# A change to a kernel

A Trainium2 kernel in raw Bass for eight cores. Each change is traced through the code before it is run; then its result is given, and at the end why.

## The inputs

From the reference program:

~~~python
kernel_name = 'mk_prb_d1_jaxref_1024_9a9a9c'
def setup_inputs(seed: int = 0):
    np.random.seed(seed)
    _w = jnp.asarray
    def _L0_attn_setup():
        import jax, jax.numpy as jnp
        import numpy as np
        DIM = 1024
        NUM_HEADS = 16
        HEAD_DIM = DIM // NUM_HEADS
        SCALE = HEAD_DIM ** (-0.5)
        WINDOW = 256
        EXT = WINDOW // 2
        B, N = (4, 4096)
        def _local_attention(x, w_qkv, b_qkv, w_proj, b_proj):
            b, n, c = x.shape
            h, hd, w, e = (NUM_HEADS, HEAD_DIM, WINDOW, EXT)
            g = n // w
            kw_len = w + 2 * e
            qkv = (x @ w_qkv.T + b_qkv).reshape(b, n, 3, h, hd).transpose(2, 0, 3, 1, 4)
            q, k, v = (qkv[0], qkv[1], qkv[2])
            qw = q.reshape(b, h, g, w, hd)
            kp = jnp.pad(k, ((0, 0), (0, 0), (e, e), (0, 0)))
            vp = jnp.pad(v, ((0, 0), (0, 0), (e, e), (0, 0)))
            idx = jnp.arange(g)[:, None] * w + jnp.arange(kw_len)[None, :]
            kw = kp[:, :, idx]
            vw = vp[:, :, idx]
            dots = jnp.einsum('bhgqd,bhgkd->bhgqk', qw, kw) * SCALE
            pos = idx - e
            valid = (pos >= 0) & (pos < n)
            dots = jnp.where(valid[None, None, :, None, :], dots, -jnp.inf)
            attn = jax.nn.softmax(dots, axis=-1)
            out = jnp.einsum('bhgqk,bhgkd->bhgqd', attn, vw)
            out = out.reshape(b, h, n, hd).transpose(0, 2, 1, 3).reshape(b, n, c)
            return out @ w_proj.T + b_proj
        key = jax.random.key(seed)
        ks = jax.random.split(key, 5)
        x = jax.random.normal(ks[0], (B, N, DIM), dtype=jnp.float32)
        w_qkv = jax.random.normal(ks[1], (3 * DIM, DIM), dtype=jnp.float32) * 0.02
        b_qkv = jnp.zeros((3 * DIM,), dtype=jnp.float32)
        w_proj = jax.random.normal(ks[2], (DIM, DIM), dtype=jnp.float32) * 0.02
        b_proj = jnp.zeros((DIM,), dtype=jnp.float32)
        return {'x': x, 'w_qkv': w_qkv, 'b_qkv': b_qkv, 'w_proj': w_proj, 'b_proj': b_proj}
    _L0_attn_in = _L0_attn_setup()
    def _L0_ffn_setup():
        import jax, jax.numpy as jnp
        import numpy as np
        E, TOP_K, D, H = (8, 2, 1024, 2048)
        B, S = (2, 2048)
        key = jax.random.key(seed)
        ks = jax.random.split(key, 10)
        s = 0.02
        return {'x': jax.random.normal(ks[0], (B, S, D), dtype=jnp.float32), 'gate_w': jax.random.normal(ks[1], (E, D), dtype=jnp.float32) * s, 'gate_b': jnp.zeros((E,), dtype=jnp.float32), 'w0': jax.random.normal(ks[2], (E, H, D), dtype=jnp.float32) * s, 'b0': jnp.zeros((E, H), dtype=jnp.float32), 'w1': jax.random.normal(ks[3], (E, H, D), dtype=jnp.float32) * s, 'b1': jnp.zeros((E, H), dtype=jnp.float32), 'w2': jax.random.normal(ks[4], (E, D, H), dtype=jnp.float32) * s, 'b2': jnp.zeros((E, D), dtype=jnp.float32)}
    _L0_ffn_in = _L0_ffn_setup()
    _d = {
        "L0_attn_x": _L0_attn_in["x"],
        "L0_attn_w_qkv": _L0_attn_in["w_qkv"],
        "L0_attn_b_qkv": _L0_attn_in["b_qkv"],
        "L0_attn_w_proj": _L0_attn_in["w_proj"],
        "L0_attn_b_proj": _L0_attn_in["b_proj"],
        "L0_ffn_gate_w": _L0_ffn_in["gate_w"],
        "L0_ffn_gate_b": _L0_ffn_in["gate_b"],
        "L0_ffn_w0": _L0_ffn_in["w0"],
        "L0_ffn_b0": _L0_ffn_in["b0"],
        "L0_ffn_w1": _L0_ffn_in["w1"],
        "L0_ffn_b1": _L0_ffn_in["b1"],
        "L0_ffn_w2": _L0_ffn_in["w2"],
        "L0_ffn_b2": _L0_ffn_in["b2"],
    }
    _x0 = _d["L0_attn_x"]
    _d["L0_attn_x"] = jax.random.normal(jax.random.fold_in(jax.random.key(seed), 1), (8, 2048, 1024), dtype=_x0.dtype)
    del _x0
    return _d
~~~

## The kernel

This version passes the check below. Parts that the changes do not touch are left out, as marked.

~~~python
import numpy as np
from contextlib import ExitStack
import concourse.bass as bass
import concourse.mybir as mybir
from concourse.bass_utils import run_bass_kernel_spmd
F32 = mybir.dt.float32
BF16 = mybir.dt.bfloat16
I32 = mybir.dt.int32
U8 = mybir.dt.uint8
AF = mybir.ActivationFunctionType
ALU = mybir.AluOpType
AX = mybir.AxisListType.X
D = 1024
T = 2048
NT = 16
NP = 8
NW = 8
NE = 8
HF = 2048
NB = 39
NB1 = NB + 1
FAR = 4096
EXP_SHIFT = -10.0
KB = 1024
NCF = 128 + 128 + 64 + 16 + 8 + 8 + 1
def klist(w):
    return [kt for kt in range(2 * w - 1, 2 * w + 3) if 0 <= kt < NT]
def halves(w):
    kl = klist(w)
    return [kl[0:2], kl[2:]]
def build_order():
    o = [("LS", 0), ("LN", 0), ("LS", 1), ("LN", 1)]
    for t in range(8):
        o.append(("XT", t))
        if t + 2 < 8:
            o += [("LS", t + 2), ("LN", t + 2)]
        o.append(("V", t, 0))
    o.append(("GS",))
    for t in range(8):
# ... lines 40 to 42 left out
    fill = {u: [] for u in range(64)}
# ... lines 44 to 46 left out
            fill[p].append(("LT", p - 1))
    for i in range(4):
        fill[2 * i + 1] += [("QK", 1, i, 0), ("QK", 1, i, 1)]
        fill[i] += [("LS", 8 + i), ("LN", 8 + i)]
        fill[1 + i] += [("XT", 8 + i)]
        fill[5 + i] += [("LS", 12 + i)]
    for i in range(4):
        fill[8 + i] += [("QK", 1, 4 + i, 0), ("QK", 1, 4 + i, 1)]
    fill[8] = [("LT", 7)] + fill[8] + [("RT1",), ("V", 8, 0)]
# ... lines 56 to 62 left out
    for p in range(8):
        fill[16 + p] += [("QK", 2, p, 0), ("QK", 2, p, 1)]
        fill[32 + p] += [("QK", 3, p, 0), ("QK", 3, p, 1)]
    fill[16] += [("RT3",)]
    for i in range(4):
        fill[18 + i] += [("LN", 12 + i)]
        fill[19 + i] += [("XT", 12 + i)]
# ... lines 70 to 93 left out
ORDER = build_order()
GUSE = {}
GEV = []
# ... lines 97 to 101 left out
GCNT = [sum(1 for x in GEV[:i + 1] if x == GEV[i]) for i in range(len(GEV))]
def build_program():
    nc = bass.Bass("TRN2", target_bir_lowering=False)
    x_in = nc.dram_tensor("x", [T, D], F32, kind="ExternalInput")
    xTc_in = nc.dram_tensor("xTc", [8 * 128, 2048], F32, kind="ExternalInput")
    wv_in = nc.dram_tensor("wv", [2 * 128, 4096], F32, kind="ExternalInput")
    wqk_in = nc.dram_tensor("wqk", [8 * 128, 2048], F32, kind="ExternalInput")
    wp_in = nc.dram_tensor("wp", [128, 8192], F32, kind="ExternalInput")
    wa_in = [nc.dram_tensor(f"wa{n}", [NE * 128, 8192], F32, kind="ExternalInput") for n in range(4)]
    wb_in = [nc.dram_tensor(f"wb{n}", [NE * 128, 4096], F32, kind="ExternalInput") for n in range(4)]
    b2p_in = nc.dram_tensor("b2p", [9, D], F32, kind="ExternalInput")
    bv_in = nc.dram_tensor("bv", [D], F32, kind="ExternalInput")
    bt_in = nc.dram_tensor("bt", [128, 1024], F32, kind="ExternalInput")
    cf_in = nc.dram_tensor("cf", [128, NCF], F32, kind="ExternalInput")
    out_hbm = nc.dram_tensor("out", [T + 128, D], F32, kind="ExternalOutput")
    xn_hbm = nc.dram_tensor("xn_scratch", [T, D], BF16)
    stack = ExitStack()
    USABLE = 206 * KB
    arena = nc.alloc_sbuf_tensor("arena", [128, USABLE], U8)
    base = nc.lookup_mloc(arena).addr
    def sb(name, shape, dtype, off):
        return nc.alloc_sbuf_tensor_at(name, shape, dtype, offset=base + off)
    OTH = 152 * KB
    pos = [OTH]
    def perm(name, shape, dtype):
        n = int(np.prod(shape[1:])) * (2 if dtype == BF16 else 4)
        t = sb(name, shape, dtype, pos[0])
        pos[0] += (n + 31) // 32 * 32
        return t
# ... lines 131 to 138 left out
    id_bf = perm("id_bf", [128, 128], BF16)
# ... lines 140 to 149 left out
    CBO = pos[0]
    cb = [sb(f"cb{i}", [128, 128], F32, CBO + i * 512) for i in range(2)]
    F = sb("F", [128, 32 * 5], F32, CBO)
# ... lines 153 to 156 left out
    wv = [sb(f"wv{h}", [128, 8 * 512], BF16, 32 * KB + h * 8 * KB) for h in range(2)]
    xnT = [sb(f"xnT{i}", [128, 8 * 512], BF16, 48 * KB + i * 8 * KB) for i in range(2)]
    XSO = [64 * KB, 68 * KB, 144 * KB, 148 * KB]
    xs = [sb(f"xs{i}", [128, D], F32, XSO[i]) for i in range(4)]
    qr = [sb(f"qr{i}", [128, NP * 512], BF16, 72 * KB + i * 8 * KB) for i in range(2)]
    kr = [sb(f"kr{i}", [128, NP * 512], BF16, 88 * KB + i * 8 * KB) for i in range(2)]
    vr = [sb(f"vr{i}", [128, D], BF16, 104 * KB + i * 2 * KB) for i in range(12)]
    xTc = [sb(f"xTc{i}", [128, 8 * 256], F32, 128 * KB + i * 8 * KB) for i in range(2)]
    wp = sb("wp", [128, 8 * D], BF16, 128 * KB)
    xnr = [sb(f"xnr{i}", [128, D], BF16, OTH + 6 * KB + i * 2 * KB) for i in range(2)]
    bvb = sb("bvb", [128, D], F32, OTH + 10 * KB)
    ABO = OTH + 14 * KB
    lgT = [sb(f"lgT{i}", [8, 256], F32, ABO + 3072 + i * KB) for i in range(2)]
    RT = [sb(f"rt{i}", [128, 128], F32, ABO + i * 512) for i in range(10)]
# ... lines 171 to 174 left out
    ohb = sb("ohb", [128, 8 * 195], BF16, ABO + 2 * KB)
    exps = [sb(f"exp{i}", [128, 1024], BF16, OTH + 19 * KB + 512 + i * 2 * KB) for i in range(4)]
    ob = [sb(f"ob{i}", [128, D], F32, OTH + 27 * KB + 512 + i * 4 * KB) for i in range(2)]
    gwT = sb("gwT9", [9, T], BF16, OTH + 35 * KB + 512)
    b2p = sb("b2p", [9, D], BF16, OTH + 39 * KB + 512)
    rc = [sb(f"rc{i}", [128, 256], F32, OTH + 41 * KB + 512 + i * KB) for i in range(2)]
    aot = [sb(f"aot{i}", [128, NP * 256], BF16, OTH + 43 * KB + 512 + i * 4 * KB) for i in range(2)]
    SMO = OTH + 51 * KB + 512
    smp = [SMO]
    def small(name, shape, dtype):
        n = int(np.prod(shape[1:])) * (2 if dtype == BF16 else 4)
        t = sb(name, shape, dtype, smp[0])
        smp[0] += (n + 31) // 32 * 32
        return t
    st6 = small("st6", [128, 12], F32)
    mv = small("mv", [128, 2 * NT], F32)
    rs = small("rs", [128, NT], F32)
    nb_ = small("nb", [128, NT], F32)
    nw = small("nw", [128, 2], F32)
    g_sb = small("g_sb", [128, 8], F32)
    t16 = [small(f"t16{i}", [128, 16], F32) for i in range(5)]
    ones_f = small("ones_f", [128, 128], F32)
    e8 = [small(f"e8{i}", [128, 8], F32) for i in range(5)]
    t32 = [small(f"t32{i}", [128, 32], F32) for i in range(2)]
    thr = small("thr", [128, 16], F32)
    lraw = small("lraw", [128, 128], F32)
    tls = sb("tls", [128, 195], F32, OTH + 51 * KB + 512 + 1344)
    assert smp[0] <= OTH + 54 * KB, smp[0] - OTH
    D0A, D1A = base, base + 72 * KB
    wex = sb("wex", [128, 64 * KB], BF16, 0)
# ... lines 205 to 221 left out
    ps01 = nc.alloc_psum_tensor("ps01", [128, 1024], F32)
    ps23 = nc.alloc_psum_tensor("ps23", [128, 1024], F32)
    psav = [nc.alloc_psum_tensor(f"psav{i}", [128, 512], F32) for i in range(2)]
    psg = [nc.alloc_psum_tensor(f"psg{i}", [128, 512], F32) for i in range(2)]
# ... lines 226 to 228 left out
    def sem(name):
        return stack.enter_context(nc.semaphore(name))
    d_cf = sem("d_cf")
    d_bvb = sem("d_bvb")
    d_x = [sem(f"d_x{i}") for i in range(4)]
    d_xn = [sem(f"d_xn{i}") for i in range(2)]
    d_xT = [sem(f"d_xT{i}") for i in range(2)]
    d_xres = [sem(f"d_xres{i}") for i in range(2)]
    d_o = [sem(f"d_o{i}") for i in range(2)]
    d_bt = sem("d_bt")
    d_wv = [sem(f"d_wv{i}") for i in range(2)]
    d_qk = [sem(f"d_qk{i}") for i in range(NP)]
# ... lines 241 to 248 left out
    s_av = sem("s_av")
# ... lines 250 to 255 left out
    s_st = sem("s_st")
    s_gd = sem("s_gd")
# ... lines 258 to 272 left out
    NH = 4 * NB
    def ghead(t, it):
        i = GUSE[it]
        if i >= 2:
            t.wait_ge(s_gd if GEV[i - 2] == "D" else s_ga, GCNT[i - 2])
        return psg[i % 2]
    def gbank(it):
        return psg[GUSE[it] % 2]
    def nhalf(u, h):
        return 2 * u + h
    def xnslice(t, k):
        c = t // 4
        o = k * 512 + (t % 4) * 128
        return xnT[c % 2][:, o:o + 128]
    def pe_program(t):
        for it in ORDER:
            n = it[0]
            if n == "XT":
# ... lines 291 to 294 left out
                t.wait_ge(s_ln, ti + 1)
                for k in range(8):
                    m = t.transpose(ps[:].bitcast(BF16)[:, k * 128:(k + 1) * 128],
                                    xnr[ti % 2][:, k * 128:(k + 1) * 128], id_bf[:])
                m.then_inc(s_g, 1)
            elif n == "V":
                ti, h = it[1:]
# ... lines 302 to 435 left out
        def dyn(off):
            r = tr[nr[0] % 4]
            nr[0] += 1
            t.reg_add(r, rp, off)
            v = bass.RuntimeValue.of_register_unchecked(r, min_val=base, max_val=base + 128 * KB - 1024,
                                                        guaranteed_mod_val=0, out_of_modulus=2)
            return a8[:, bass.ds(v - base, 1024)].bitcast(BF16)
# ... lines 443 to 458 left out
        def t_step(s):
            t.wait_ge(s_act, s + 1)
            if s >= 1:
                t.wait_ge(s_at, s)
            for j in range(4):
                m = t.transpose(psg[0][:].bitcast(BF16)[:, j * 128:(j + 1) * 128],
                                act[s % 2][:, j * 128:(j + 1) * 128], id_bf[:])
            m.then_inc(s_t, 1)
        def h_step(s, which):
            b, nn = divmod(s, 4)
            dst = (ph1 if which == 0 else ph0)[s % 2]
            for k in range(8):
                o = which * 8192 + k * 1024
                if nn == 0:
                    rhs = sa0[:, o // 2:o // 2 + 512]
                else:
                    rhs = dyn(16 * KB * (nn - 1) + o)
                m = t.matmul(dst, xTb[b % 2][:, k * 128:(k + 1) * 128], rhs, start=k == 0, stop=k == 7)
            return m
# ... lines 478 to 513 left out
    def dve_program(v):
# ... lines 515 to 523 left out
        def te(ap):
            return ap.rearrange("p (t e) -> p t e", e=8)
        def be(ap, n=NT):
            return ap[:, :, None].broadcast_to([128, n, 8])
        def bt_(ap):
            return ap[:, None, :].broadcast_to([128, NT, 8])
        def col(ap):
            return ap[:, :, None]
        M1, M2, L, A0, A1, A2 = (RT[i][:] for i in range(6))
        W = RT[8][:]
        MB = RT[9][:].bitcast(BF16)[:, 0:128]
        m1, m2, w1, w2, ee = (x[:] for x in t16)
        nblk, C, C2, st8, n8 = (x[:] for x in e8)
        for it in ORDER:
            n = it[0]
            if n == "LS":
                ti = it[1]
                v.wait_ge(d_x[ti % 4], 16 * (ti // 4 + 1))
                for h in range(2):
                    v.bn_stats(st6[:, h * 6:(h + 1) * 6], xs[ti % 4][:, h * 512:(h + 1) * 512])
                v.drain()
                mcol = mv[:, 2 * ti:2 * ti + 1]
                vcol = mv[:, 2 * ti + 1:2 * ti + 2]
                rcol = rs[:, ti:ti + 1]
                v.bn_aggr(mv[:, 2 * ti:2 * ti + 2], st6[:].rearrange("p (a b) -> p a b", b=6))
                v.drain()
                v.tensor_scalar(out=vcol, in0=vcol, scalar1=1e-5, scalar2=None, op0=ALU.add)
                v.drain()
                v.tensor_scalar(out=nw[:, 0:1].bitcast(I32), in0=vcol.bitcast(I32), scalar1=-0.5,
                                scalar2=float(0x5F3759DF), op0=ALU.mult, op1=ALU.add)
                v.drain()
                for step in range(3):
                    to = rcol if step == 2 else nw[:, 0:1]
                    v.tensor_tensor(nw[:, 1:2], nw[:, 0:1], nw[:, 0:1], ALU.mult)
                    v.drain()
                    v.scalar_tensor_tensor(out=nw[:, 1:2], in0=nw[:, 1:2], scalar=-0.5, in1=vcol, op0=ALU.mult,
                                           op1=ALU.mult)
                    v.drain()
                    v.scalar_tensor_tensor(out=to, in0=nw[:, 1:2], scalar=1.5, in1=nw[:, 0:1], op0=ALU.add,
                                           op1=ALU.mult)
                    v.drain()
                v.scalar_tensor_tensor(out=nb_[:, ti:ti + 1], in0=mcol, scalar=-1.0, in1=rcol, op0=ALU.mult,
                                       op1=ALU.mult).then_inc(s_st, 1)
            elif n == "V":
                ti, h = it[1:]
                v.wait_ge(s_g, GUSE[it] + 1)
# ... lines 570 to 573 left out
            elif n == "GS":
                v.wait_ge(s_g, GUSE[it] + 1)
                v.tensor_copy(g_sb[:], gbank(it)[:, 0:8]).then_inc(s_gd, 1)
            elif n == "QK" and it[3] == 0:
                c, p, _w = it[1:]
                v.wait_ge(s_g, GUSE[it] + 1)
                v.tensor_scalar(out=qr[c % 2][:, p * 512:(p + 1) * 512], in0=gbank(it)[:], scalar1=bqk[:, p:p + 1],
                                scalar2=None, op0=ALU.add).then_inc(s_gd, 1)
            elif n == "LG":
                v.wait_ge(s_g, GUSE[it] + 1)
                v.tensor_copy(lgT[it[1] % 2][:], gbank(it)[0:8, 0:256]).then_inc(s_gd, 1)
            elif n == "LT":
                j = it[1]
# ... lines 587 to 628 left out
            elif n == "RK":
                v.wait_ge(s_g, GUSE[it] + 1)
                v.tensor_copy(RT[6][:], gbank(it)[:, 0:128])
                v.tensor_copy(RT[7][:], gbank(it)[:, 128:256]).then_inc(s_gd, 1)
            elif n == "GW":
                j = it[1]
                v.wait_ge(s_g, GUSE[it] + 1)
                v.tensor_copy(gwT[0:8, j * 512:(j + 1) * 512], gbank(it)[0:8, :]).then_inc(s_gd, 1)
            elif n == "RT3":
                v.drain()
                a, bq = RT[7][:], L
                for sft, o in ((8, L), (16, A0), (32, A1), (64, A2)):
# ... lines 641 to 645 left out
                v.tensor_tensor(L, A2, RT[7][:], ALU.subtract)
                v.drain()
                v.tensor_tensor(A0, L, RT[6][:], ALU.add)
                c816 = RT[4][:].rearrange("p (e j) -> p e j", j=16)
                v.tensor_tensor(c816, n8[:, :, None].broadcast_to([128, 8, 16]),
                                thr[:, None, :].broadcast_to([128, 8, 16]), ALU.is_gt)
                v.drain()
# ... lines 653 to 661 left out
                    a = o
                v.tensor_tensor(st8, C, nblk, ALU.subtract)
                v.drain()
                for k, M in ((0, M1), (1, M2)):
                    v.tensor_tensor(A1, M, A0, ALU.mult)
                    v.tensor_tensor(te(A2), te(M), bt_(st8), ALU.mult)
                    v.drain()
                    v.tensor_reduce(col(lo[:, k * 16:(k + 1) * 16]), te(A1), AX, ALU.add)
                    v.tensor_reduce(col(bid[:, k * 16:(k + 1) * 16]), te(A2), AX, ALU.add)
                    v.drain()
                c3 = cmp3[:].rearrange("p (a j) -> p a j", j=15)
                v.tensor_tensor(c3, lo[:, :, None].broadcast_to([128, 32, 15]),
                                thr[:, None, 1:16].broadcast_to([128, 32, 15]), ALU.is_ge)
                v.drain()
# ... lines 676 to 691 left out
                    v.drain()
                    v.tensor_tensor(F3[:, :, f + 1], F3[:, :, f], tb, ALU.subtract)
                v.drain()
                c7 = [x[:].rearrange("p (b e) -> p b e", e=7) for x in blk7]
                E, odd, stE, lc, last, an, base_, even, tmp = (x[:] for x in btmp)
                ib = iota[:, 0:NB1]
                v.tensor_tensor(c7[0], ib[:, :, None].broadcast_to([128, NB1, 7]),
# ... lines 699 to 715 left out
                v.drain()
                v.scalar_tensor_tensor(out=idx_s[:], in0=last[:, 0:NB], scalar=-float(FAR), in1=base_[:, 0:NB],
                                       op0=ALU.mult, op1=ALU.add)
                for i in range(3):
                    v.tensor_scalar(out=an, in0=lc, scalar1=float(i), scalar2=None, op0=ALU.is_equal)
                    if i:
                        v.scalar_tensor_tensor(out=tmp, in0=lc, scalar=float(i), in1=last, op0=ALU.is_lt, op1=ALU.mult)
# ... lines 723 to 772 left out
                v.drain().then_inc(s_tab, 1)
            elif n == "PROJ":
                ti, h = it[1:]
                v.wait_ge(d_xres[ti % 2], 16 * (ti // 2 + 1))
                v.wait_ge(s_g, GUSE[it] + 1)
                hs = slice(h * 512, (h + 1) * 512)
                v.tensor_tensor(ob[ti % 2][:, hs], ob[ti % 2][:, hs], gbank(it)[:], ALU.add).then_inc(s_gd, 1)
            elif n == "AV":
                u = it[1]
                w, p = divmod(u, 8)
# ... lines 783 to 791 left out
        def bias_block(b):
            v.reg_load(rb, bta_t[0:1, b:b + 1])
            val = bass.RuntimeValue.of_register_unchecked(rb, min_val=btA, max_val=btA + 7 * 512,
                                                          guaranteed_mod_val=0, out_of_modulus=4)
            v.tensor_copy(cb[b % 2][:], b8[:, bass.ds(val - btA, 512)].bitcast(F32))
        def bias_rows(s):
            b, nn = divmod(s, 4)
            for j in range(2):
                for q in range(4):
                    lane = 16 * j + 4 * nn + q
                    v.stream_shuffle(brow[s % 2][j][:, q * 128:(q + 1) * 128], cb[b % 2][:], [lane] * 32)
# ... lines 803 to 825 left out
    def act_program(s):
        for it in ORDER:
            n = it[0]
            if n == "LN":
                ti = it[1]
                s.wait_ge(s_st, ti + 1)
                if ti >= 2:
                    s.wait_ge(s_g, GUSE[("XT", ti - 2)] + 1)
                    s.wait_ge(d_xn[ti % 2], 16 * (ti // 2))
                s.activation(out=xnr[ti % 2][:], in_=xs[ti % 4][:], func=AF.Identity, bias=nb_[:, ti:ti + 1],
                             scale=rs[:, ti:ti + 1]).then_inc(s_ln, 1)
            elif n == "XT":
                ti = it[1]
# ... lines 839 to 842 left out
                s.activation(out=xnT[c % 2][:].rearrange("p (k x) -> p k x", x=512)[:, :, (ti % 4) * 128:(ti % 4 + 1) * 128],
                             in_=gbank(it)[:].bitcast(BF16).rearrange("p (k x) -> p k x", x=128),
                             func=AF.Copy).then_inc(s_ga, 1)
            elif n == "QK" and it[3] == 1:
                c, p, _w = it[1:]
                s.wait_ge(s_g, GUSE[it] + 1)
                s.activation(out=kr[c % 2][:, p * 512:(p + 1) * 512], in_=gbank(it)[:], func=AF.Identity,
                             bias=bqk[:, 8 + p:9 + p], scale=1.0).then_inc(s_ga, 1)
            elif n == "S":
                u, h = it[1:]
# ... lines 853 to 867 left out
        def at_step(q):
            s.wait_ge(s_t, q + 1)
            if q >= 3:
                s.wait_ge(s_y, q - 2)
            s.activation(out=acT[q % 3][:], in_=psg[0][:].bitcast(BF16)[:, 0:512],
                         func=AF.Copy).then_inc(s_at, 1)
        def ye_step(b):
            s.wait_ge(s_y, 4 * b + 4)
            if b >= 3:
                s.wait_ge(d_sc, 16 * (b - 2))
            for h in range(2):
                m = s.activation(out=yb[b % 3][:, h * 512:(h + 1) * 512], in_=psav[h][:], func=AF.Copy,
                                 scale=gate[:, b:b + 1])
            m.then_inc(s_ye, 1)
        s.wait_ge(s_tab, 1)
        s.wait_ge(s_gd, sum(1 for x in GEV if x == "D"))
        s.wait_ge(d_o[0], 16 * 8)
        s.wait_ge(d_o[1], 16 * 8)
        for q in range(NH):
            b, nn = divmod(q, 4)
            s.wait_ge(s_t1, q + 1)
# ... lines 889 to 902 left out
    def sp_program(q):
        def load_x(ti):
            q.dma_start(out=xs[ti % 4][:], in_=x_in[ti * 128:(ti + 1) * 128, :]).then_inc(d_x[ti % 4], 16)
        def load_xT(j):
            q.dma_start(out=xTc[j % 2][:], in_=xTc_in[j * 128:(j + 1) * 128, :]).then_inc(d_xT[j % 2], 16)
        def load_res(ti):
            q.dma_start(out=ob[ti % 2][:], in_=x_in[ti * 128:(ti + 1) * 128, :]).then_inc(d_xres[ti % 2], 16)
        load_x(0)
        q.dma_start(out=cf[:], in_=cf_in[:]).then_inc(d_cf, 16)
        for ti in range(1, 4):
            load_x(ti)
        q.dma_start(out=bvb[:], in_=bv_in[None, :].partition_broadcast(128)).then_inc(d_bvb, 16)
        for it in ORDER:
            n = it[0]
            if n == "LN":
                ti = it[1]
                q.wait_ge(s_ln, ti + 1)
                q.dma_start(out=xn_hbm[ti * 128:(ti + 1) * 128, :], in_=xnr[ti % 2][:]).then_inc(d_xn[ti % 2], 16)
                if ti < 4 or 8 <= ti < 12:
                    load_x(ti + 4)
            elif n == "V" and it[1:] == (0, 1):
                q.wait_ge(s_g, GUSE[it] + 1)
# ... lines 925 to 935 left out
            elif n == "PROJ" and it[2] == 1:
                ti = it[1]
                q.wait_ge(s_gd, GCNT[GUSE[it]])
                q.dma_start(out=out_hbm[ti * 128:(ti + 1) * 128, :], in_=ob[ti % 2][:]).then_inc(d_o[ti % 2], 16)
                if ti + 2 < NT:
                    q.wait_ge(d_o[ti % 2], 16 * (ti // 2 + 1))
                    load_res(ti + 2)
            elif n == "TAB":
                q.wait_ge(s_g, GUSE[("XT", 15)] + 1)
                q.wait_ge(d_xn[0], 16 * 8)
                q.wait_ge(d_xn[1], 16 * 8)
                q.dma_start(out=bt[:], in_=bt_in[:]).then_inc(d_bt, 16)
    def pool_program(g):
        for h in range(2):
            g.dma_start(out=wv[h][:], in_=wv_in[h * 128:(h + 1) * 128, :]).then_inc(d_wv[h], 16)
        for p in range(NP):
            g.dma_start(out=wqk[p][:], in_=wqk_in[p * 128:(p + 1) * 128, :]).then_inc(d_qk[p], 16)
        g.dma_start(out=b2p[:], in_=b2p_in[:]).then_inc(d_b2p, 16)
# ... lines 954 to 958 left out
        def rows(out, table, idx, b, sm):
            g.indirect_dma_start(out=out, out_offset=None, in_=table[:],
                                 in_offset=bass.IndirectOffsetOnAxis(ap=idx[:, b:b + 1], axis=0),
                                 bounds_check=last_w, oob_is_err=False).then_inc(sm, 16)
        def gather(b):
            g.indirect_dma_start(out=xr[b % 3][:], out_offset=None, in_=xn_hbm[:],
                                 in_offset=bass.IndirectOffsetOnAxis(ap=tok_g[:, b:b + 1], axis=0),
                                 bounds_check=last_t, oob_is_err=False).then_inc(d_xr[b % 3], 16)
        def scatter(b):
            g.wait_ge(s_ye, b + 1)
            if b:
                g.wait_ge(d_sc, 16 * b)
            g.indirect_dma_start(out=out_hbm[:], out_offset=bass.IndirectOffsetOnAxis(ap=tok_s[:, b:b + 1], axis=0),
                                 in_=yb[b % 3][:], in_offset=None, bounds_check=last_o, oob_is_err=True,
                                 compute_op=ALU.add).then_inc(d_sc, 16)
        g.wait_ge(s_tab, 1)
        g.wait_ge(d_xn[0], 16 * 8)
        g.wait_ge(d_xn[1], 16 * 8)
        g.wait_ge(s_g, max(GUSE[("QK", 3, 7, 1)], GUSE[("V", 15, 1)]) + 1)
        g.wait_ge(s_gd, GCNT[GUSE[("V", 15, 1)]])
        for b in range(3):
            gather(b)
# ... lines 981 to 986 left out
        for n in (1, 2, 3):
            g.dma_start(out=sbn[n][:], in_=wb_in[n][0:128, :]).then_inc(d_b[n], 16)
        g.wait_ge(s_ao, 64)
        for b in range(NB):
            if b:
                g.wait_ge(s_y, 4 * b - 1)
                rows(sbn[2][:], wb_in[2], idx_s, b - 1, d_b[2])
# ... lines 994 to 1001 left out
                for q in range(2):
                    rows(wad[q][0], wa_in[1], idx_d[2][q], b, d_a[1])
            if b:
                if b == 1:
                    g.wait_ge(d_o[0], 16 * 8)
                    g.wait_ge(d_o[1], 16 * 8)
                scatter(b - 1)
            if b + 1 < NB:
                g.wait_ge(s_h0, 4 * b + 3)
# ... lines 1011 to 1026 left out
                rows(sbn[1][:], wb_in[1], idx_s, b, d_b[1])
        scatter(NB - 1)
        g.wait_ge(d_sc, 16 * NB)
        g.wait_ge(d_o[0], 16 * 8)
        g.wait_ge(d_o[1], 16 * 8)
    with nc.Block() as block:
        @block.tensor
        def _(t):
            pe_program(t)
        @block.vector
        def _(v):
            dve_program(v)
        @block.scalar
        def _(s):
            act_program(s)
        @block.sync
        def _(q):
            sp_program(q)
        @block.gpsimd
        def _(g):
            pool_program(g)
    stack.close()
    return nc
def host_layout(L0_attn_w_qkv, L0_attn_b_qkv, L0_attn_w_proj, L0_attn_b_proj, L0_ffn_gate_w, L0_ffn_gate_b,
# ... lines 1051 to 1055 left out
    wv = c(wvT.transpose(2, 1, 0, 3).reshape(256, 4096))
# ... lines 1057 to 1066 left out
    bt = c(np.tile(lanes.transpose(1, 0, 2).reshape(32, 1024), (4, 1)))
# ... lines 1068 to 1080 left out
def core_layout(x):
    return {
        "x": np.ascontiguousarray(x),
        "xTc": np.ascontiguousarray(x.T.reshape(8, 128, 8, 256).transpose(2, 1, 0, 3).reshape(1024, 2048)),
    }
def kernel(L0_attn_x, L0_attn_w_qkv, L0_attn_b_qkv, L0_attn_w_proj, L0_attn_b_proj,
           L0_ffn_gate_w, L0_ffn_gate_b, L0_ffn_w0, L0_ffn_b0, L0_ffn_w1, L0_ffn_b1,
           L0_ffn_w2, L0_ffn_b2):
    x = np.asarray(L0_attn_x, dtype=np.float32)
    shared = host_layout(L0_attn_w_qkv, L0_attn_b_qkv, L0_attn_w_proj, L0_attn_b_proj, L0_ffn_gate_w,
                         L0_ffn_gate_b, L0_ffn_w0, L0_ffn_b0, L0_ffn_w1, L0_ffn_b1, L0_ffn_w2, L0_ffn_b2)
    in_maps = [dict(shared, **core_layout(x[c])) for c in range(8)]
    nc = build_program()
    res = run_bass_kernel_spmd(nc, in_maps, core_ids=list(range(8)))
    out = np.stack([np.asarray(res.results[c]["out"])[:T] for c in range(8)], axis=0)
    return np.ascontiguousarray(out.astype(np.float32))
~~~

## The check

Each version is built for the chip and then run in the instruction-level simulator with its race detector on. The run must end, and the outputs must be finite and agree with the reference within bounds. A version can fail by a data race, a semaphore race, a deadlock, NaN or inf, wrong values, a read of memory that it has not written, or a refusal by the build. The simulator fills memory that was never written with NaN and refuses most reads of bytes that still belong to an earlier tile.

## Change 1, to the kernel above

~~~diff
--- before.py
+++ after.py
@@ -29,11 +29,13 @@
     kl = klist(w)
     return [kl[0:2], kl[2:]]
 def build_order():
-    o = [("LS", 0), ("LN", 0), ("LS", 1), ("LN", 1)]
+    o = [("LS", 0), ("LS", 1), ("NW", 0, 2), ("LN", 0), ("LN", 1), ("LS", 2), ("LS", 3), ("NW", 2, 2)]
     for t in range(8):
+        if t == 2:
+            o += [("LS", i) for i in range(4, 8)] + [("NW", 4, 4)]
         o.append(("XT", t))
         if t + 2 < 8:
-            o += [("LS", t + 2), ("LN", t + 2)]
+            o.append(("LN", t + 2))
         o.append(("V", t, 0))
     o.append(("GS",))
     for t in range(8):
@@ -47,9 +49,10 @@
             fill[p].append(("LT", p - 1))
     for i in range(4):
         fill[2 * i + 1] += [("QK", 1, i, 0), ("QK", 1, i, 1)]
-        fill[i] += [("LS", 8 + i), ("LN", 8 + i)]
-        fill[1 + i] += [("XT", 8 + i)]
-        fill[5 + i] += [("LS", 12 + i)]
+        fill[i // 2] += [("LS", 8 + i)] + ([("NW", 8, 4)] if i == 3 else [])
+        fill[2 + i] += [("LN", 8 + i)]
+        fill[3 + i] += [("XT", 8 + i)]
+        fill[5 + i // 2] += [("LS", 12 + i)] + ([("NW", 12, 4)] if i == 3 else [])
     for i in range(4):
         fill[8 + i] += [("QK", 1, 4 + i, 0), ("QK", 1, 4 + i, 1)]
     fill[8] = [("LT", 7)] + fill[8] + [("RT1",), ("V", 8, 0)]
@@ -63,7 +66,8 @@
     for p in range(8):
         fill[16 + p] += [("QK", 2, p, 0), ("QK", 2, p, 1)]
         fill[32 + p] += [("QK", 3, p, 0), ("QK", 3, p, 1)]
-    fill[16] += [("RT3",)]
+    for i in range(6):
+        fill[16 + i] += [("RT3", i)]
     for i in range(4):
         fill[18 + i] += [("LN", 12 + i)]
         fill[19 + i] += [("XT", 12 + i)]
@@ -163,7 +167,8 @@
     vr = [sb(f"vr{i}", [128, D], BF16, 104 * KB + i * 2 * KB) for i in range(12)]
     xTc = [sb(f"xTc{i}", [128, 8 * 256], F32, 128 * KB + i * 8 * KB) for i in range(2)]
     wp = sb("wp", [128, 8 * D], BF16, 128 * KB)
-    xnr = [sb(f"xnr{i}", [128, D], BF16, OTH + 6 * KB + i * 2 * KB) for i in range(2)]
+    xnr = [sb(f"xnr{i}", [128, D], BF16, (80 if i < 4 else 88) * KB + i * 2 * KB) for i in range(8)]
+    xnr += [sb(f"xnr{8 + i}", [128, D], BF16, OTH + 6 * KB + i * 2 * KB) for i in range(2)]
     bvb = sb("bvb", [128, D], F32, OTH + 10 * KB)
     ABO = OTH + 14 * KB
     lgT = [sb(f"lgT{i}", [8, 256], F32, ABO + 3072 + i * KB) for i in range(2)]
@@ -175,6 +180,7 @@
     ohb = sb("ohb", [128, 8 * 195], BF16, ABO + 2 * KB)
     exps = [sb(f"exp{i}", [128, 1024], BF16, OTH + 19 * KB + 512 + i * 2 * KB) for i in range(4)]
     ob = [sb(f"ob{i}", [128, D], F32, OTH + 27 * KB + 512 + i * 4 * KB) for i in range(2)]
+    ob += [sb(f"ob{2 + i}", [128, D], F32, (112 + 4 * i) * KB) for i in range(2)]
     gwT = sb("gwT9", [9, T], BF16, OTH + 35 * KB + 512)
     b2p = sb("b2p", [9, D], BF16, OTH + 39 * KB + 512)
     rc = [sb(f"rc{i}", [128, 256], F32, OTH + 41 * KB + 512 + i * KB) for i in range(2)]
@@ -190,7 +196,7 @@
     mv = small("mv", [128, 2 * NT], F32)
     rs = small("rs", [128, NT], F32)
     nb_ = small("nb", [128, NT], F32)
-    nw = small("nw", [128, 2], F32)
+    nw = small("nw", [128, 12], F32)
     g_sb = small("g_sb", [128, 8], F32)
     t16 = [small(f"t16{i}", [128, 16], F32) for i in range(5)]
     ones_f = small("ones_f", [128, 128], F32)
@@ -198,7 +204,7 @@
     t32 = [small(f"t32{i}", [128, 32], F32) for i in range(2)]
     thr = small("thr", [128, 16], F32)
     lraw = small("lraw", [128, 128], F32)
-    tls = sb("tls", [128, 195], F32, OTH + 51 * KB + 512 + 1344)
+    tls = sb("tls", [128, 195], F32, OTH + 51 * KB + 512 + 1376)
     assert smp[0] <= OTH + 54 * KB, smp[0] - OTH
     D0A, D1A = base, base + 72 * KB
     wex = sb("wex", [128, 64 * KB], BF16, 0)
@@ -231,10 +237,11 @@
     d_cf = sem("d_cf")
     d_bvb = sem("d_bvb")
     d_x = [sem(f"d_x{i}") for i in range(4)]
+    d_xne = sem("d_xne")
     d_xn = [sem(f"d_xn{i}") for i in range(2)]
     d_xT = [sem(f"d_xT{i}") for i in range(2)]
-    d_xres = [sem(f"d_xres{i}") for i in range(2)]
-    d_o = [sem(f"d_o{i}") for i in range(2)]
+    d_xres = [sem(f"d_xres{i}") for i in range(4)]
+    d_o = [sem(f"d_o{i}") for i in range(4)]
     d_bt = sem("d_bt")
     d_wv = [sem(f"d_wv{i}") for i in range(2)]
     d_qk = [sem(f"d_qk{i}") for i in range(NP)]
@@ -280,6 +287,12 @@
         return psg[GUSE[it] % 2]
     def nhalf(u, h):
         return 2 * u + h
+    def oslot(t):
+        return t % 2 if t < 10 else (t - 8) % 4
+    def ocount(t):
+        return sum(1 for i in range(t + 1) if oslot(i) == oslot(t))
+    def xnrow(t):
+        return xnr[t if t < 8 else 8 + t % 2]
     def xnslice(t, k):
         c = t // 4
         o = k * 512 + (t % 4) * 128
@@ -295,7 +308,7 @@
                 t.wait_ge(s_ln, ti + 1)
                 for k in range(8):
                     m = t.transpose(ps[:].bitcast(BF16)[:, k * 128:(k + 1) * 128],
-                                    xnr[ti % 2][:, k * 128:(k + 1) * 128], id_bf[:])
+                                    xnrow(ti)[:, k * 128:(k + 1) * 128], id_bf[:])
                 m.then_inc(s_g, 1)
             elif n == "V":
                 ti, h = it[1:]
@@ -542,28 +555,29 @@
                 for h in range(2):
                     v.bn_stats(st6[:, h * 6:(h + 1) * 6], xs[ti % 4][:, h * 512:(h + 1) * 512])
                 v.drain()
-                mcol = mv[:, 2 * ti:2 * ti + 1]
-                vcol = mv[:, 2 * ti + 1:2 * ti + 2]
-                rcol = rs[:, ti:ti + 1]
                 v.bn_aggr(mv[:, 2 * ti:2 * ti + 2], st6[:].rearrange("p (a b) -> p a b", b=6))
                 v.drain()
-                v.tensor_scalar(out=vcol, in0=vcol, scalar1=1e-5, scalar2=None, op0=ALU.add)
-                v.drain()
-                v.tensor_scalar(out=nw[:, 0:1].bitcast(I32), in0=vcol.bitcast(I32), scalar1=-0.5,
+            elif n == "NW":
+                t0_, k = it[1:]
+                mcol = mv[:, 2 * t0_:2 * (t0_ + k):2]
+                vcol = mv[:, 2 * t0_ + 1:2 * (t0_ + k):2]
+                rcol = rs[:, t0_:t0_ + k]
+                ya, yb_, vv = nw[:, 0:k], nw[:, 4:4 + k], nw[:, 8:8 + k]
+                v.tensor_scalar(out=vv, in0=vcol, scalar1=1e-5, scalar2=None, op0=ALU.add)
+                v.drain()
+                v.tensor_scalar(out=ya.bitcast(I32), in0=vv.bitcast(I32), scalar1=-0.5,
                                 scalar2=float(0x5F3759DF), op0=ALU.mult, op1=ALU.add)
                 v.drain()
                 for step in range(3):
-                    to = rcol if step == 2 else nw[:, 0:1]
-                    v.tensor_tensor(nw[:, 1:2], nw[:, 0:1], nw[:, 0:1], ALU.mult)
-                    v.drain()
-                    v.scalar_tensor_tensor(out=nw[:, 1:2], in0=nw[:, 1:2], scalar=-0.5, in1=vcol, op0=ALU.mult,
-                                           op1=ALU.mult)
-                    v.drain()
-                    v.scalar_tensor_tensor(out=to, in0=nw[:, 1:2], scalar=1.5, in1=nw[:, 0:1], op0=ALU.add,
-                                           op1=ALU.mult)
-                    v.drain()
-                v.scalar_tensor_tensor(out=nb_[:, ti:ti + 1], in0=mcol, scalar=-1.0, in1=rcol, op0=ALU.mult,
-                                       op1=ALU.mult).then_inc(s_st, 1)
+                    to = rcol if step == 2 else ya
+                    v.tensor_tensor(yb_, ya, ya, ALU.mult)
+                    v.drain()
+                    v.scalar_tensor_tensor(out=yb_, in0=yb_, scalar=-0.5, in1=vv, op0=ALU.mult, op1=ALU.mult)
+                    v.drain()
+                    v.scalar_tensor_tensor(out=to, in0=yb_, scalar=1.5, in1=ya, op0=ALU.add, op1=ALU.mult)
+                    v.drain()
+                v.scalar_tensor_tensor(out=nb_[:, t0_:t0_ + k], in0=mcol, scalar=-1.0, in1=rcol, op0=ALU.mult,
+                                       op1=ALU.mult).then_inc(s_st, k)
             elif n == "V":
                 ti, h = it[1:]
                 v.wait_ge(s_g, GUSE[it] + 1)
@@ -576,6 +590,8 @@
                 v.tensor_copy(g_sb[:], gbank(it)[:, 0:8]).then_inc(s_gd, 1)
             elif n == "QK" and it[3] == 0:
                 c, p, _w = it[1:]
+                if c == 1 and p == 0:
+                    v.wait_ge(d_xne, 16 * 8)
                 v.wait_ge(s_g, GUSE[it] + 1)
                 v.tensor_scalar(out=qr[c % 2][:, p * 512:(p + 1) * 512], in0=gbank(it)[:], scalar1=bqk[:, p:p + 1],
                                 scalar2=None, op0=ALU.add).then_inc(s_gd, 1)
@@ -634,7 +650,7 @@
                 j = it[1]
                 v.wait_ge(s_g, GUSE[it] + 1)
                 v.tensor_copy(gwT[0:8, j * 512:(j + 1) * 512], gbank(it)[0:8, :]).then_inc(s_gd, 1)
-            elif n == "RT3":
+            elif n == "RT3" and it[1] == 0:
                 v.drain()
                 a, bq = RT[7][:], L
                 for sft, o in ((8, L), (16, A0), (32, A1), (64, A2)):
@@ -646,6 +662,8 @@
                 v.tensor_tensor(L, A2, RT[7][:], ALU.subtract)
                 v.drain()
                 v.tensor_tensor(A0, L, RT[6][:], ALU.add)
+                v.drain()
+            elif n == "RT3" and it[1] == 1:
                 c816 = RT[4][:].rearrange("p (e j) -> p e j", j=16)
                 v.tensor_tensor(c816, n8[:, :, None].broadcast_to([128, 8, 16]),
                                 thr[:, None, :].broadcast_to([128, 8, 16]), ALU.is_gt)
@@ -662,6 +680,7 @@
                     a = o
                 v.tensor_tensor(st8, C, nblk, ALU.subtract)
                 v.drain()
+            elif n == "RT3" and it[1] == 2:
                 for k, M in ((0, M1), (1, M2)):
                     v.tensor_tensor(A1, M, A0, ALU.mult)
                     v.tensor_tensor(te(A2), te(M), bt_(st8), ALU.mult)
@@ -669,6 +688,7 @@
                     v.tensor_reduce(col(lo[:, k * 16:(k + 1) * 16]), te(A1), AX, ALU.add)
                     v.tensor_reduce(col(bid[:, k * 16:(k + 1) * 16]), te(A2), AX, ALU.add)
                     v.drain()
+            elif n == "RT3" and it[1] == 3:
                 c3 = cmp3[:].rearrange("p (a j) -> p a j", j=15)
                 v.tensor_tensor(c3, lo[:, :, None].broadcast_to([128, 32, 15]),
                                 thr[:, None, 1:16].broadcast_to([128, 32, 15]), ALU.is_ge)
@@ -692,6 +712,7 @@
                     v.drain()
                     v.tensor_tensor(F3[:, :, f + 1], F3[:, :, f], tb, ALU.subtract)
                 v.drain()
+            elif n == "RT3" and it[1] == 4:
                 c7 = [x[:].rearrange("p (b e) -> p b e", e=7) for x in blk7]
                 E, odd, stE, lc, last, an, base_, even, tmp = (x[:] for x in btmp)
                 ib = iota[:, 0:NB1]
@@ -716,6 +737,7 @@
                 v.drain()
                 v.scalar_tensor_tensor(out=idx_s[:], in0=last[:, 0:NB], scalar=-float(FAR), in1=base_[:, 0:NB],
                                        op0=ALU.mult, op1=ALU.add)
+            elif n == "RT3" and it[1] == 5:
                 for i in range(3):
                     v.tensor_scalar(out=an, in0=lc, scalar1=float(i), scalar2=None, op0=ALU.is_equal)
                     if i:
@@ -773,10 +795,11 @@
                 v.drain().then_inc(s_tab, 1)
             elif n == "PROJ":
                 ti, h = it[1:]
-                v.wait_ge(d_xres[ti % 2], 16 * (ti // 2 + 1))
+                v.wait_ge(d_xres[oslot(ti)], 16 * ocount(ti))
+                obt = ob[oslot(ti)]
                 v.wait_ge(s_g, GUSE[it] + 1)
                 hs = slice(h * 512, (h + 1) * 512)
-                v.tensor_tensor(ob[ti % 2][:, hs], ob[ti % 2][:, hs], gbank(it)[:], ALU.add).then_inc(s_gd, 1)
+                v.tensor_tensor(obt[:, hs], obt[:, hs], gbank(it)[:], ALU.add).then_inc(s_gd, 1)
             elif n == "AV":
                 u = it[1]
                 w, p = divmod(u, 8)
@@ -828,11 +851,11 @@
             n = it[0]
             if n == "LN":
                 ti = it[1]
-                s.wait_ge(s_st, ti + 1)
-                if ti >= 2:
+                s.wait_ge(s_st, 2 if ti < 2 else 4 if ti < 4 else ti // 4 * 4 + 4)
+                if ti >= 10:
                     s.wait_ge(s_g, GUSE[("XT", ti - 2)] + 1)
-                    s.wait_ge(d_xn[ti % 2], 16 * (ti // 2))
-                s.activation(out=xnr[ti % 2][:], in_=xs[ti % 4][:], func=AF.Identity, bias=nb_[:, ti:ti + 1],
+                    s.wait_ge(d_xn[ti % 2], 16 * ((ti - 8) // 2))
+                s.activation(out=xnrow(ti)[:], in_=xs[ti % 4][:], func=AF.Identity, bias=nb_[:, ti:ti + 1],
                              scale=rs[:, ti:ti + 1]).then_inc(s_ln, 1)
             elif n == "XT":
                 ti = it[1]
@@ -845,6 +868,8 @@
                              func=AF.Copy).then_inc(s_ga, 1)
             elif n == "QK" and it[3] == 1:
                 c, p, _w = it[1:]
+                if c == 1 and p == 0:
+                    s.wait_ge(d_xne, 16 * 8)
                 s.wait_ge(s_g, GUSE[it] + 1)
                 s.activation(out=kr[c % 2][:, p * 512:(p + 1) * 512], in_=gbank(it)[:], func=AF.Identity,
                              bias=bqk[:, 8 + p:9 + p], scale=1.0).then_inc(s_ga, 1)
@@ -881,8 +906,8 @@
             m.then_inc(s_ye, 1)
         s.wait_ge(s_tab, 1)
         s.wait_ge(s_gd, sum(1 for x in GEV if x == "D"))
-        s.wait_ge(d_o[0], 16 * 8)
-        s.wait_ge(d_o[1], 16 * 8)
+        for i in range(2):
+            s.wait_ge(d_o[i], 16 * 6)
         for q in range(NH):
             b, nn = divmod(q, 4)
             s.wait_ge(s_t1, q + 1)
@@ -906,7 +931,7 @@
         def load_xT(j):
             q.dma_start(out=xTc[j % 2][:], in_=xTc_in[j * 128:(j + 1) * 128, :]).then_inc(d_xT[j % 2], 16)
         def load_res(ti):
-            q.dma_start(out=ob[ti % 2][:], in_=x_in[ti * 128:(ti + 1) * 128, :]).then_inc(d_xres[ti % 2], 16)
+            q.dma_start(out=ob[oslot(ti)][:], in_=x_in[ti * 128:(ti + 1) * 128, :]).then_inc(d_xres[oslot(ti)], 16)
         load_x(0)
         q.dma_start(out=cf[:], in_=cf_in[:]).then_inc(d_cf, 16)
         for ti in range(1, 4):
@@ -917,8 +942,11 @@
             if n == "LN":
                 ti = it[1]
                 q.wait_ge(s_ln, ti + 1)
-                q.dma_start(out=xn_hbm[ti * 128:(ti + 1) * 128, :], in_=xnr[ti % 2][:]).then_inc(d_xn[ti % 2], 16)
-                if ti < 4 or 8 <= ti < 12:
+                if ti < 4:
+                    load_x(ti + 4)
+                q.dma_start(out=xn_hbm[ti * 128:(ti + 1) * 128, :],
+                            in_=xnrow(ti)[:]).then_inc(d_xne if ti < 8 else d_xn[ti % 2], 16)
+                if 8 <= ti < 12:
                     load_x(ti + 4)
             elif n == "V" and it[1:] == (0, 1):
                 q.wait_ge(s_g, GUSE[it] + 1)
@@ -936,18 +964,27 @@
             elif n == "PROJ" and it[2] == 1:
                 ti = it[1]
                 q.wait_ge(s_gd, GCNT[GUSE[it]])
-                q.dma_start(out=out_hbm[ti * 128:(ti + 1) * 128, :], in_=ob[ti % 2][:]).then_inc(d_o[ti % 2], 16)
-                if ti + 2 < NT:
-                    q.wait_ge(d_o[ti % 2], 16 * (ti // 2 + 1))
-                    load_res(ti + 2)
+                q.dma_start(out=out_hbm[ti * 128:(ti + 1) * 128, :],
+                            in_=ob[oslot(ti)][:]).then_inc(d_o[oslot(ti)], 16)
+                if ti == 6:
+                    q.wait_ge(s_av, 40)
+                    load_res(10)
+                    load_res(11)
+                nxt = [i for i in range(ti + 1, NT) if oslot(i) == oslot(ti)]
+                if nxt:
+                    q.wait_ge(d_o[oslot(ti)], 16 * ocount(ti))
+                    load_res(nxt[0])
             elif n == "TAB":
                 q.wait_ge(s_g, GUSE[("XT", 15)] + 1)
-                q.wait_ge(d_xn[0], 16 * 8)
-                q.wait_ge(d_xn[1], 16 * 8)
+                q.wait_ge(d_xn[0], 16 * 4)
+                q.wait_ge(d_xn[1], 16 * 4)
                 q.dma_start(out=bt[:], in_=bt_in[:]).then_inc(d_bt, 16)
     def pool_program(g):
-        for h in range(2):
-            g.dma_start(out=wv[h][:], in_=wv_in[h * 128:(h + 1) * 128, :]).then_inc(d_wv[h], 16)
+        g.wait_ge(d_x[1], 16)
+        g.dma_start(out=wv[0][:], in_=wv_in[0:128, :]).then_inc(d_wv[0], 16)
+        g.wait_ge(d_x[3], 16)
+        g.dma_start(out=wv[1][:], in_=wv_in[128:256, :]).then_inc(d_wv[1], 16)
+        g.wait_ge(d_x[3], 32)
         for p in range(NP):
             g.dma_start(out=wqk[p][:], in_=wqk_in[p * 128:(p + 1) * 128, :]).then_inc(d_qk[p], 16)
         g.dma_start(out=b2p[:], in_=b2p_in[:]).then_inc(d_b2p, 16)
@@ -972,8 +1009,9 @@
                                  in_=yb[b % 3][:], in_offset=None, bounds_check=last_o, oob_is_err=True,
                                  compute_op=ALU.add).then_inc(d_sc, 16)
         g.wait_ge(s_tab, 1)
-        g.wait_ge(d_xn[0], 16 * 8)
-        g.wait_ge(d_xn[1], 16 * 8)
+        g.wait_ge(d_xne, 16 * 8)
+        g.wait_ge(d_xn[0], 16 * 4)
+        g.wait_ge(d_xn[1], 16 * 4)
         g.wait_ge(s_g, max(GUSE[("QK", 3, 7, 1)], GUSE[("V", 15, 1)]) + 1)
         g.wait_ge(s_gd, GCNT[GUSE[("V", 15, 1)]])
         for b in range(3):
@@ -987,6 +1025,8 @@
         for n in (1, 2, 3):
             g.dma_start(out=sbn[n][:], in_=wb_in[n][0:128, :]).then_inc(d_b[n], 16)
         g.wait_ge(s_ao, 64)
+        for i in range(4):
+            g.wait_ge(d_o[i], 16 * (6 if i < 2 else 2))
         for b in range(NB):
             if b:
                 g.wait_ge(s_y, 4 * b - 1)
@@ -1002,9 +1042,6 @@
                 for q in range(2):
                     rows(wad[q][0], wa_in[1], idx_d[2][q], b, d_a[1])
             if b:
-                if b == 1:
-                    g.wait_ge(d_o[0], 16 * 8)
-                    g.wait_ge(d_o[1], 16 * 8)
                 scatter(b - 1)
             if b + 1 < NB:
                 g.wait_ge(s_h0, 4 * b + 3)
@@ -1027,8 +1064,6 @@
                 rows(sbn[1][:], wb_in[1], idx_s, b, d_b[1])
         scatter(NB - 1)
         g.wait_ge(d_sc, 16 * NB)
-        g.wait_ge(d_o[0], 16 * 8)
-        g.wait_ge(d_o[1], 16 * 8)
     with nc.Block() as block:
         @block.tensor
         def _(t):
~~~

### Trace

1. The diff, hunk by hunk.
 - `build_order`: LayerNorm statistics split into `LS` and a batched `NW`; `LN`, `XT`, `LS` fills move; `RT3` becomes six pieces in fills 16..21.
 - SBUF: `xnr` grows to ten buffers, `ob` to four, `nw` to 12 columns, and `tls` shifts 32 bytes.
 - Semaphores: `d_xne` is new; `d_xres` and `d_o` become four each; `s_st` rises by `k`.
 - Helpers: `oslot`, `ocount`, `xnrow`.
 - DVE: `NW` branch, `d_xne` wait in `QK`, `RT3` pieces, `PROJ` slots. ACT: `LN` waits, `d_xne` wait in `QK`, `d_o` waits.
 - SP: early `load_x`, new stores, `s_av` wait at tile 6. Pool: paced weight loads, `d_o` waits moved before the block loop.

2. Opening order. ORDER runs LS0, LS1, NW(0,2), LN0, LN1, LS2, LS3, NW(2,2), XT0, LN2, V0, XT1, LN3, V1, LS4..7, NW(4,4), XT2, LN4. Could LS7 wait for ever? It needs `d_x[3]` at 32, so `load_x(7)`, which SP issues after `s_ln` reaches 4 (LN3). LN3 needs `s_st` 4, given by NW(2,2), and lies on ACT behind the XT1 evacuation. All of these come earlier in ORDER, so no cycle forms.

3. `s_st` totals 2, 4, 8, 12, 16. ACT waits 2 for tiles 0-1, 4 for 2-3, then `ti // 4 * 4 + 4`: 8, 12, 16. They match. `then_inc(s_st, k)` steps by 2 or 4; the Trainium skill's overview lists compute semaphores as stepping by 1. Nothing printed shows a builder check that refuses a larger step, so a small risk stays open.

4. `NW` arithmetic. For (4,4), `mv[:, 9:16:2]` gives columns 9, 11, 13, 15 and `mv[:, 8:16:2]` gives 8, 10, 12, 14: four each. `ya`, `yb_`, `vv` are columns 0-3, 4-7, 8-11 of `nw`. Every dependent pair has a `v.drain()` between, and `LS` ends in a drain, so `mv` is settled. The last operation reads only `mv` and `rs`. Epsilon now goes into `vv` instead of `vcol`; the result is the same.

5. Small area in bytes: 64+128+64+64 = 320, `nw` 64 → 384, `g_sb` 416, `t16` 736, `ones_f` 1248, `e8` 1408, `t32` 1664, `thr` 1728, `lraw` 2240. From 51.5 KB that ends at 52736 + 2240 = 54976, below 55296. `tls` at 1376 is where `e8[4]` starts; before, with `nw` at 32 bytes, 1344 was also `e8[4]`. The overlay is unchanged.

6. Do the new `xnr` buffers hit `kr[0]`, written by QK chunk 0 with no wait? The offset is `88 * KB + i * 2 * KB` with i = 4..7, so 96..104 KB, which is `kr[1]`; i = 0..3 give 80..88 KB, which is `qr[1]`. Both are first written by QK chunk 1, and p = 0 comes first in fill 1. `v.wait_ge(d_xne, 16 * 8)` and the same line on ACT cover the eight stores; 128 is the full total, so a partial count cannot pass. PE reads by XT0..7 precede the `s_g` value awaited. SP issues those stores at LN0..LN7, ahead of QK 1.

7. Tiles 8..15 alternate `xnr[8]`, `xnr[9]`. LN10 waits XT8 and `d_xn[0]` ≥ 16, and LN15 waits XT13 and `d_xn[1]` ≥ 48. Stores 8, 10, 12, 14 total 64, which TAB and Pool await. Fill 3 holds XT8 then LN9, fill 4 XT9 then LN10, fill 5 XT10 then LN11: every wait points backwards. NW(8,4) is in fill 1, LN8 in fill 2.

8. LS12..15 need LN8..11. LS12, LS13 are in fill 5 and their LN8, LN9 in fills 2 and 3. LS15 is in fill 6, LN11 in fill 5. They close. The loads of x8..x11 are in left-out SP lines, so LS10 and LS11 moving to fill 1 cannot be fully judged; LS8 already stood in fill 0 before.

9. `xs` reuse. `load_x(ti+4)` now comes before the xn store but still after `q.wait_ge(s_ln, ti + 1)`, so the ACT reader is finished, and the DVE statistics were finished through `s_st`.

10. `ob` slots: slot 0 takes 0, 2, 4, 6, 8, 12, slot 1 takes 1, 3, 5, 7, 9, 13, slot 2 takes 10, 14, slot 3 takes 11, 15. Counts 6, 6, 2, 2 give 96, 96, 32, 32, the awaited values. PROJ 8 hands over to 12 after `d_o[0]` ≥ 80; 10 hands over to 14 after `d_o[2]` ≥ 16.

11. `ob[2]`, `ob[3]` at 112..120 KB are `vr[4..7]`. With twelve slots, tiles 16..19 would reuse them and do not exist. Tile 7 is last read by w = 4 (`klist` 7..10), units 32..39. `q.wait_ge(s_av, 40)` covers that if `s_av` counts units; its increment is unseen.

12. Does SP standing at PROJ(6,1) until unit 39 block anything? PROJ 7 uses `load_res(7)`, issued at PROJ(5,1). PROJ 8 and 9 belong to window 4, after unit 39. All LN items are past. The TAB position is left out; it must follow XT15 (fill 22), and only a spot between PROJ(6,1) and unit 39 could stall.

13. `RT3` pieces. Piece 0 gained a drain; pieces 1, 2 and 3 end in one. Piece 4 ends writing `idx_s`, and piece 5 starts by reading `lc`, drained earlier, as before. `last`, `base_`, `lc`, `an`, `tmp` are locals of the function and survive; the interleaved branches printed rebind `ti`, `h`, `c`, `p`, `_w`, `u`, `w`, `obt`, `hs`. Fills 16..21 keep the order.

14. Pool waits. `d_x[1]` ≥ 16, `d_x[3]` ≥ 16 and 32: x7 needs LN3, behind V0, whose `wv[0]` waits only on `d_x[1]`. No cycle. The removed final `d_o` waits are now ahead of the block loop, before any scatter into `out_hbm` and before the loop's loads. ACT waits 96 for slots 0 and 1; slots 2 and 3 are covered by Pool. The gather waits `d_xne` too.

15. Weighing. No printed line gives a fault. The riskiest new access is `load_res(10)` into `vr[4..7]`, closed by `q.wait_ge(s_av, 40)`; next are the `xnr` overlays on `qr[1]` and `kr[1]`, closed by the `d_xne` waits. What remains is the unseen TAB position and x8..x11 loads, either of which would be a hang, and the `s_st` step. The forecast is a pass.

Verdict before the run: it passes the check (chance of passing: 75 in 100).

### Result

The version passed the check. It also gave the right result on a Trainium2 chip.

## Why change 1 passed

A near version failed with a data race:

~~~text
RaceCondition: Single-core race (core 0)
WRITE(vr0_85) without proper synchronization with prior op READ(xnr6_106) that updates d_xne to 112, but this WRITE only waited on d_xne >= 48. The prior op is SDMA packets on HWDGE queue of SP (qSPDynamicHW) engines 0,1,2,3,4,5,6,7,8,9,10,11,12,13,14,15 (#16 on engine 0).
Prior Instruction I-17760 :  SP DMACopy out=[dt.bfloat16@xn_scratch_set+786432:[[1024, 128], [1, 1024]]] in=[dt.bfloat16@xnr6_106_set:[[1024, 128], [1, 1024]]] queue=qSPDynamicHW mode=Copy oob_is_err=True cce_op=AluOpType.bypass single_packet=False ant_dge_precooked=True  update:S[d_xne]+=16
[cut]
~~~

From that version to this one:

~~~diff
--- before.py
+++ after.py
@@ -168,5 +168,5 @@
     xTc = [sb(f"xTc{i}", [128, 8 * 256], F32, 128 * KB + i * 8 * KB) for i in range(2)]
     wp = sb("wp", [128, 8 * D], BF16, 128 * KB)
-    xnr = [sb(f"xnr{i}", [128, D], BF16, (80 if i < 4 else 92) * KB + i * 2 * KB) for i in range(8)]
+    xnr = [sb(f"xnr{i}", [128, D], BF16, (80 if i < 4 else 88) * KB + i * 2 * KB) for i in range(8)]
     xnr += [sb(f"xnr{8 + i}", [128, D], BF16, OTH + 6 * KB + i * 2 * KB) for i in range(2)]
     bvb = sb("bvb", [128, D], F32, OTH + 10 * KB)
~~~

The easiest place to break is the overlay of the early `xnr` buffers on SBUF that other tensors own. With `(80 if i < 4 else 88) * KB + i * 2 * KB`, buffers 0 to 3 fill 80 to 88 KB, which is `qr[1]`, and 4 to 7 fill 96 to 104 KB, which is `kr[1]`. `vr[0]` starts at 104 KB, so the overlay stops at its edge. `qr[1]` and `kr[1]` are first written by QK of chunk 1. There DVE and ACT each wait `d_xne` for 16 * 8 = 128, the total of the eight stores.

The near version had 92, which put buffers 4 to 7 at 100 to 108 KB and `xnr[6]` at 104 to 106 KB, exactly `vr[0]`. The message names that pair: a write of `vr0` against the SP store that reads `xnr6` and takes `d_xne` to 112. That is the seventh store; its offset 786432 is 6 * 128 * 1024, tile 6. The write is likely V(0, 1), because V(0, 0) stands before LN 6 in ORDER; its lines are left out. The 128 waits stand at the QK writes of chunk 1; by the message, this write was ordered only behind a `d_xne` count of 48, three stores' worth, and not behind 112. The rule comes from the message: a write must be synchronized with the prior DMA that reads those bytes, here the store that takes `d_xne` to 112.

The trace in hindsight. The forecast was right. No step that the verdict rests on proved false, but two are worded too widely. Step 9 holds only for tiles 0 to 3: for tiles 8 to 11 `load_x(ti + 4)` still follows the xn store. In step 15 `load_res(10)` fills only `ob[2]`, which is `vr[4]` and `vr[5]`; `vr[6]` and `vr[7]` are filled by `load_res(11)`. Step 6 decided it: it recounted 96 to 104 KB, matched that to `kr[1]`, and tied `qr[1]` and `kr[1]` to the `d_xne` waits of 128. The near version failed in just that sum. Step 15 ranked the `ob` overlay on `vr[4..7]` as riskier; that is a judgement, and the run shows no fault there. The result settles the open doubts for this program: the `s_st` steps of 2 and 4 in step 3, the left-out loads of tiles 8 to 11 in step 8, the unseen `s_av` increment in step 11, and the TAB position in step 12. Steps 8, 11 and 12 rested in part on left-out lines; the chip run also gave right values.

To carry over. When a change overlays new buffers on a later tensor's bytes, work out each buffer's start and end, and check that every later write of those bytes is ordered after the DMAs that read the overlay, as here by a wait for their full count.
